# A change to a kernel

A Trainium2 kernel in Tile for eight cores. Each change is traced through the code before it is run; then its result is given, and at the end why.

## The inputs

From the reference program:

~~~python
kernel_name = 'mk_sandwich_d1_jaxref_r8_e9c993'
~~~

The reference program's inputs, by name, type and shape, before any split over the cores:

~~~text
L0_attn_x: bfloat16 [16, 512, 128]
L0_attn_wq_lat: bfloat16 [128, 32]
L0_attn_wk_lat: bfloat16 [128, 32]
L0_attn_wv_lat: bfloat16 [128, 32]
L0_attn_wq_heads: bfloat16 [32, 128]
L0_attn_wk_heads: bfloat16 [32, 128]
L0_attn_wv_heads: bfloat16 [32, 128]
L0_attn_w_proj: bfloat16 [128, 128]
L0_attn_b_proj: bfloat16 [128]
L0_ffn_Ws1: bfloat16 [128, 512]
L0_ffn_bs1: bfloat16 [512]
L0_ffn_Ws2: bfloat16 [256, 128]
L0_ffn_bs2: bfloat16 [128]
L0_ffn_We1: bfloat16 [12, 128, 768]
L0_ffn_be1: bfloat16 [12, 768]
L0_ffn_We2: bfloat16 [12, 384, 128]
L0_ffn_be2: bfloat16 [12, 128]
L0_ffn_Wr: bfloat16 [128, 12]
L0_ffn_br: bfloat16 [12]
~~~

## The kernel

This version passes the check below.

~~~python
import concourse.bass as bass
import concourse.tile as tile
from concourse import mybir
BF = mybir.dt.bfloat16
F16 = mybir.dt.float16
F32 = mybir.dt.float32
U32 = mybir.dt.uint32
I16 = mybir.dt.int16
ACTF = mybir.ActivationFunctionType
ALU = mybir.AluOpType
AX = mybir.AxisListType
RD = 4
NS = 1024
WIN = [min(512, NS // (r + 1)) for r in range(12)]
CAP = [320, 216, 170, 160, 148, 128, 112, 96, 88, 80, 72, 64]
ES = 768 + 384
ET = mybir.EngineType
def input_shard_spec():
    return {"L0_attn_x": (("core_a", "core_b", "hbm"), None, None)}
def kernel(tc, ins, outs):
    nc = tc.nc
    out = outs[0]
    V, G, S, T = nc.vector, nc.gpsimd, nc.scalar, nc.tensor
    SC = 1.0 / (8.0 ** 0.5)
    EPS = 1e-5
    with tc.sbuf_pool(name="const", bufs=1) as cp, tc.sbuf_pool(name="work", bufs=2) as wp, \
            tc.sbuf_pool(name="pp", bufs=5) as ppool, \
            tc.psum_pool(name="ps_m", bufs=2) as ps_m:
        cm_s, cm_y = tc.psum_pool(name="ps_s", bufs=2), tc.psum_pool(name="ps_y", bufs=1)
        ps_s, ps_y = cm_s.__enter__(), cm_y.__enter__()
        S.preload_act_table_set("natural_log_exp_and_others")
        x = cp.tile([128, 8, 128], BF, name="x")
        lat = cp.tile([128, 96], BF, name="lat")
        hd, hdv = cp.tile([64, 128], BF, name="hd"), cp.tile([32, 128], BF, name="hdv")
        hds = [hd, hd, hdv]
        xin = lambda b: ins["L0_attn_x"][b, :, :].rearrange("(h p t) c -> p h (t c)", h=2, t=2)
        xh = lambda b: x[:, 4 * b:4 * b + 4, :].rearrange("p (h t) c -> p h (t c)", h=2)
        nc.sync.dma_start(out=xh(0)[:, 0], in_=xin(0)[:, 0])
        ld = lambda e, i, n: (e.dma_start(out=lat[:, 32 * i:32 * i + 32], in_=ins[f"L0_attn_w{n}_lat"][:, :]),
                              e.dma_start(out=hd[32 * i:32 * i + 32, :] if i < 2 else hdv[:], in_=ins[f"L0_attn_w{n}_heads"][:, :]))
        ld(nc.scalar, 0, "q")
        ld(nc.sync, 1, "k")
        nc.sync.dma_start(out=xh(0)[:, 1], in_=xin(0)[:, 1])
        ld(nc.sync, 2, "v")
        nc.sync.dma_start(out=xh(1), in_=xin(1))
        wproj = cp.tile([128, 128], BF, name="wproj")
        nc.sync.dma_start(out=wproj[:], in_=ins["L0_attn_w_proj"][:, :])
        bproj = cp.tile([128, 128], BF, name="bproj")
        nc.sync.dma_start(out=bproj[:], in_=ins["L0_attn_b_proj"][:].rearrange("(o c) -> o c", o=1).broadcast_to([128, 128]))
        wraw = cp.tile([128, 524], BF, name="wraw")
        wall = cp.tile([128, 12, ES], BF, name="wall")
        wflat = wall[:].rearrange("p e h -> p (e h)")
        brow = cp.tile([128, 524], BF, name="brow")
        brs = [wp.tile([128, 8, 512], BF, name="Pw")[:].rearrange("p a b -> p (a b)")[:, 0:2304] for _ in range(2)]
        be = ins["L0_ffn_be1"][:, :].rearrange("(o e) h -> o e h", o=1)
        one = lambda a: a.rearrange("(o c) -> o c", o=1)
        nc.sync.dma_start(out=wraw[0:127, 0:512], in_=ins["L0_ffn_Ws1"][0:127, :])
        nc.sync.dma_start(out=wraw[0:127, 512:524], in_=ins["L0_ffn_Wr"][0:127, :])
        nc.sync.dma_start(out=wraw[127:128, 0:512], in_=one(ins["L0_ffn_bs1"][:]))
        nc.sync.dma_start(out=wraw[127:128, 512:524], in_=one(ins["L0_ffn_br"][:]))
        nc.sync.dma_start(out=wall[127:128, :, 0:768], in_=be)
        ws2 = cp.tile([128, 2, 128], BF, name="ws2")
        nc.sync.dma_start(out=ws2[:], in_=ins["L0_ffn_Ws2"][:, :].rearrange("(k p) d -> p k d", p=128))
        b2 = cp.tile([128, 128], BF, name="b2")
        gT = [cp.tile([128, 512], BF, name=f"gT{b}") for b in range(2)]
        for e in range(0, 12, 3):
            nc.sync.dma_start(out=wall[0:127, e:e + 3, 0:768],
                              in_=ins["L0_ffn_We1"][e:e + 3, 0:127, :].rearrange("e p h -> p e h"))
        for k in range(3):
            nc.sync.dma_start(out=wall[:, :, 768 + 128 * k:896 + 128 * k], in_=ins["L0_ffn_We2"][:, 128 * k:128 * k + 128, :].rearrange("e p d -> p e d"))
        identb = cp.tile([128, 128], BF, name="identb")
        ident = cp.tile([128, 128], F16, name="ident")
        ones = cp.tile([128, 128], BF, name="ones")
        tri = cp.tile([128, 128], BF, name="tri")
        mq = cp.tile([128, 8], F32, name="mq")
        epsc = cp.tile([128, 1], F32, name="epsc")
        nhalf = cp.tile([128, 8], F32, name="nhalf")
        onesj = cp.tile([128, 4, 32], BF, name="onesj")
        wpe = cp.tile([128, 128], BF, name="wpe")
        u32 = lambda ap: ap.bitcast(U32)
        vp, xg = [], []
        for b in range(2):
            vp.append(cp.tile([128, 4, 16, 32], BF, name=f"vp{b}"))
            xg.append(cp.tile([128, NS + 512], F16, name=f"xg{b}"))
        man = tc.manual_schedule(engines={ET.PE, ET.Activation, ET.DVE, ET.Pool})
        man.__enter__()
        V.memset(onesj[:], 0.0)
        V.memset(wpe[:], 0.0)
        G.memset(ones[:], 1.0)
        G.affine_select(out=identb[:], in_=ones[:], pattern=[[1, 128]], compare_op=ALU.is_equal, fill=0.0, base=0, channel_multiplier=-1)
        V.memset(epsc[:], EPS)
        V.memset(nhalf[:], -0.5)
        for j in range(4):
            V.memset(onesj[:, j, 8 * j:8 * j + 8], 1.0)
        V.memset(vp[0][:], 0.0)
        V.tensor_copy(out=ident[:], in_=identb[:])
        V.tensor_reduce(out=mq[:], in_=identb[:].rearrange("p (i j d) -> p j i d", i=2, j=8), axis=AX.XY, op=ALU.add)
        def warm(n):
            pm = ps_m.tile([128, 2, 128], F32, name="pm", tag="m")
            for _ in range(n):
                T.matmul(pm[:], lhsT=wpe[:], rhs=wpe[:].unsqueeze(1).broadcast_to([128, 2, 128]), start=True, stop=True)
        iota12 = cp.tile([128, 12], F32, name="iota12")
        iota_s = cp.tile([128, NS], F16, name="iota_s")
        info0 = cp.tile([128, 4], F32, name="info0")
        eoff = cp.tile([128, 12], F32, name="eoff")
        def late_consts():
            G.memset(u32(b2[:]), 0)
            nc.sync.dma_start(out=b2[0:12, :], in_=ins["L0_ffn_be2"][:, :])
            nc.sync.dma_start(out=b2[12:13, :], in_=one(ins["L0_ffn_bs2"][:]))
            G.memset(u32(brow[96:128, :]), 0)
            for t_ in brs:
                G.memset(u32(t_[96:128]), 0)
            G.memset(u32(vp[1][:].rearrange("p a b c -> p (a b c)")), 0)
            G.affine_select(out=tri[:], in_=ones[:], pattern=[[1, 128]], compare_op=ALU.is_gt, fill=0.0, base=0, channel_multiplier=-1)
            G.iota(iota12[:], pattern=[[1, 12]], base=0, channel_multiplier=0, allow_small_or_imprecise_dtypes=True)
            G.iota(iota_s[:], pattern=[[1, NS]], base=0, channel_multiplier=0, allow_small_or_imprecise_dtypes=True)
            G.iota(info0[:], pattern=[[128, 4]], base=0, channel_multiplier=1, allow_small_or_imprecise_dtypes=True)
            G.iota(eoff[:], pattern=[[ES, 12]], base=0, channel_multiplier=0, allow_small_or_imprecise_dtypes=True)
            for b in range(2):
                G.memset(u32(gT[b][:]), 0)
                G.memset(u32(xg[b][:, NS:]), 0)
            nc.sync.dma_start(out=brow[0:127, 0:512], in_=ins["L0_ffn_Ws1"][127:128, :].broadcast_to([127, 512]))
            nc.sync.dma_start(out=brow[0:127, 512:524], in_=ins["L0_ffn_Wr"][127:128, :].broadcast_to([127, 12]))
        ws1 = cp.tile([128, 524], F16, name="ws1")
        wall16 = wflat.bitcast(F16).rearrange("p (e h) -> p e h", e=12)
        def fold_weights():
            V.tensor_tensor(out=ws1[:], in0=wraw[:], in1=brow[:], op=ALU.subtract)
            for e in range(0, 12, 3):
                r3 = lambda a: a.rearrange("p (e h) -> p e h", e=3)
                br_ = brs[(e // 3) % 2]
                nc.sync.dma_start(out=r3(br_[0:127]), in_=ins["L0_ffn_We1"][e:e + 3, 127:128, :].rearrange("e p h -> p e h").broadcast_to([127, 3, 768]))
                yield
                V.tensor_tensor(out=wall16[:, e:e + 3, 0:768], in0=wall[:, e:e + 3, 0:768], in1=r3(br_), op=ALU.subtract)
        def drain(g):
            for _ in g:
                pass
        def ln_stats(src, n, tag, act=False):
            st = wp.tile([128, n, 6], F32, name="st", tag="st" + tag)
            mv = wp.tile([128, n, 2], F32, name="mv", tag="mv" + tag)
            rs = wp.tile([128, n], F32, name="rs", tag="rs" + tag)
            for t in range(n):
                V.bn_stats(out=st[:, t, :], in_=src(t))
            for t in range(n):
                V.bn_aggr(out=mv[:, t, :], in_=st[:, t, :])
            if act:
                S.activation(out=rs[:], in_=mv[:, :, 1], func=ACTF.Ln, bias=epsc[:])
                S.activation(out=rs[:], in_=rs[:], func=ACTF.Exp, scale=-0.5)
            else:
                V.tensor_scalar(out=rs[:], in0=mv[:, :, 1], scalar1=EPS, scalar2=None, op0=ALU.add)
                G.tensor_tensor(out=rs[:], in0=rs[:], in1=nhalf[:, 0:n], op=ALU.pow)
            return mv, rs
        def normalized(src, mv, rs, xn, t0, n):
            for t in range(n):
                V.tensor_scalar(out=xn[:, t0 + t, :], in0=src(t), scalar1=mv[:, t, 0:1], scalar2=rs[:, t:t + 1], op0=ALU.subtract, op1=ALU.mult)
        mine = cp.tile([128, 8, 128], BF, name="mine")
        x1 = cp.tile([128, 8, 128], F32, name="x1")
        wqkv = cp.tile([128, 384], F16, name="wqkv")
        def qkv_weights(i0, i1):
            rows = slice(32 * i0, 32 * i1)
            n = 32 * (i1 - i0)
            pt = ps_m.tile([96, 128], BF, name="pm", tag="m")
            T.transpose(pt[0:n], lat[:, rows], identb[:])
            latT = wp.tile([64, 128], BF, name="latT")
            warm(1)
            V.tensor_copy(out=latT[0:n], in_=pt[0:n])
            pw = ps_s.tile([128, 2, 512], F32, name="s_ps") if i0 == 0 else ps_m.tile([128, 1, 512], F32, name="pm", tag="m")
            for i in range(i1 - i0):
                T.matmul(pw[:, i, 0:128], lhsT=latT[32 * i:32 * i + 32, :], rhs=hds[i0 + i][32 * i:32 * i + 32, :], start=True, stop=True, tile_position=(32 * i, 0))
            S.copy(out=wqkv[:, 128 * i0:128 * i1].rearrange("p (a c) -> p a c", c=128), in_=pw[:, 0:i1 - i0, 0:128])
        def qkv(b, h, st):
            src = lambda t: x[:, 4 * b + 2 * h + t, :]
            first = b + h == 0
            mv, rs = ln_stats(src, 2, "a", act=(b == 0))
            yield
            xn = wp.tile([128, 2, 128], F16, name="xna")
            normalized(src, mv, rs, xn, 0, 2)
            yield
            pT = ps_m.tile([128, 2, 128], F16, name="pm", tag="m")
            for t in range(2):
                T.transpose(pT[:, t, :], xn[:, t, :], ident[:])
            xT = wp.tile([128, 256], F16, name="xTa")
            V.tensor_copy(out=xT[:].rearrange("c (p t) -> c p t", t=2), in_=pT[:].rearrange("c t p -> c p t"))
            yield
            if h == 0:
                st["qm"] = wp.tile([128, 8, 512], F16, name="qm")
                st["kT"] = wp.tile([128, 512], F16, name="kT")
            qs = slice(256 * h, 256 * h + 256)
            qm, kT = st["qm"], st["kT"]
            pq = ps_m.tile([128, 2, 256], F32, name="pm", tag="m")
            for i in range(2):
                T.matmul(pq[:, i, :], lhsT=wqkv[:, 128 * i:128 * i + 128], rhs=xT[:], start=True, stop=True)
            masks = (0, 1, 4, 5, 2, 3, 6, 7)
            if first:
                for j in masks[:2]:
                    S.activation(out=qm[:, j, qs], in_=pq[:, 0, :], func=ACTF.Copy, scale=mq[:, j:j + 1])
                masks = masks[2:]
            V.tensor_copy(out=kT[:, qs], in_=pq[:, 1, :])
            qT = wp.tile([128, 512], F16, name="qT", tag="qT")
            V.tensor_copy(out=qT[:, 0:256], in_=pq[:, 0, :])
            for j in masks:
                V.tensor_scalar(out=qm[:, j, qs], in0=qT[:, 0:256], scalar1=mq[:, j:j + 1], scalar2=None, op0=ALU.mult)
            yield
            pv = ps_m.tile([128, 2, 128], F32, name="pm", tag="m")
            for t in range(2):
                T.matmul(pv[:, t, :], lhsT=xT[:, 128 * t:128 * t + 128], rhs=wqkv[:, 256:384], start=True, stop=True)
            pv5 = pv[:].rearrange("p t (i j d) -> p t i j d", i=4, j=4)
            for j in range(4):
                V.tensor_copy(out=vp[b][:, 2 * h:2 * h + 2, j::4, 8 * j:8 * j + 8], in_=pv5[:, :, :, j, :])
        GROUPS = [[(j, 0, 256 * (j % 2), 0, 256) for j in jj] for jj in ((0, 1), (2, 3))]
        GROUPS += [[(j, 1, 128 * j, 128, 128) for j in range(4)]]
        GROUPS += [[(j, kb, 256 * kb, 256, 256) for kb in (0, 1)] for j in range(4)]
        GROUPS += [[(j, 2, 256 * (j % 2), 256, 256) for j in jj] for jj in ((0, 1), (2, 3))]
        GROUPS += [[(j, 3, 128 * j, 384, 128) for j in range(4)]]
        NG, NA = len(GROUPS), 3
        def s_mm(b, st, u):
            segs, sp = GROUPS[u // 2], u % 2
            s_ps = ps_s.tile([128, 2, 512], F32, name="s_ps")
            for (j, kb, co, q0, n) in segs:
                for s in range(2):
                    hs = slice(64 * s, 64 * s + 64)
                    T.matmul(s_ps[:, s, co:co + n], lhsT=st["kT"][hs, 128 * kb:128 * kb + 128],
                             rhs=st["qm"][hs, 4 * sp + j, q0:q0 + n], start=True, stop=True, tile_position=(64 * s, 0))
            st["s", u] = s_ps
        def softexp(b, st, u):
            segs = GROUPS[u // 2]
            P = ppool.tile([128, 2, 512], BF, name="P")
            S.activation(out=P[:], in_=st.pop(("s", u))[:], func=ACTF.Exp, scale=SC)
            kb = segs[0][1]
            v_ = None
            if kb in (1, 3) and len(segs) == 4:
                v_ = P[:].rearrange("p s (a q) -> p s a q", a=4)
                pat = [[0, 2], [0, 4], [1, 128]]
            elif segs[-1][1] == kb:
                v_ = P[:].rearrange("p s (a q) -> p s a q", a=2)[:, :, :, 0:128]
                pat = [[0, 2], [0, 2], [1, 128]]
            if v_ is not None:
                G.affine_select(out=v_, in_=v_, pattern=pat, compare_op=ALU.is_ge, fill=0.0, base=0, channel_multiplier=-1)
            st["p", u] = P
        def pv_mm(b, st, gi, den):
            h = int(gi >= NA)
            if gi in (0, NA) and not den:
                st["YD", h] = ps_y.tile([128, 2, 256], F32, name="YD", tag=f"YD{h}")
            dst = st["YD", h]
            first = bool(gi in (0, NA) and not den)
            last = bool(gi in (NA - 1, NG - 1) and den)
            Ps = [st["p", 2 * gi], st["p", 2 * gi + 1]]
            for si, (j, kb, co, q0, n) in enumerate(GROUPS[gi]):
                for i in range(4):
                    lh = onesj[:, j, :] if den else vp[b][:, kb, 4 * i + j, :]
                    T.matmul(dst[32 * i:32 * i + 32, den, q0 - 256 * h:q0 - 256 * h + n], lhsT=lh, rhs=Ps[i % 2][:, i // 2, co:co + n],
                             start=(first and si == 0), stop=(last and si == len(GROUPS[gi]) - 1), tile_position=(0, 32 * i), skip_group_check=True)
        def normalize(b, st, h):
            yd = st["YD", h]
            rec = wp.tile([128, 256], F32, name="rec")
            S.activation(out=rec[:], in_=yd[:, 1, :], func=ACTF.Ln)
            S.activation(out=rec[:], in_=rec[:], func=ACTF.Exp, scale=-1.0)
            yT = wp.tile([128, 256], BF, name="yT")
            V.tensor_tensor(out=yT[:], in0=yd[:, 0, :], in1=rec[:], op=ALU.mult)
            st["yT", h] = yT
        def post(b, st, h):
            yT = st["yT", h]
            pa = ps_m.tile([128, 2, 128], F32, name="pm", tag="m")
            T.matmul(pa[:], lhsT=identb[:], rhs=bproj[:].unsqueeze(1).broadcast_to([128, 2, 128]), start=True, stop=False, skip_group_check=True)
            for t in range(2):
                T.matmul(pa[:, t, :], lhsT=yT[:].rearrange("p (q t) -> p t q", t=2)[:, t, :], rhs=wproj[:], start=False, stop=(t == 1), skip_group_check=True)
            if h == 0:
                st["xn2"] = wp.tile([128, 4, 128], F16, name="xn2")
                st["xT2"] = wp.tile([128, 512], F16, name="xT2")
                st["mx"] = wp.tile([128, 4, 8], F32, name="mx")
                st["ix"] = wp.tile([128, 4, 8], U32, name="ix")
                st["sel2"] = wp.tile([128, 2, 4, 12], F32, name="sel2")
                st["sel"] = wp.tile([128, 4, 12], BF, name="sel")
            hs = slice(2 * h, 2 * h + 2)
            mv, rs = ln_stats(lambda t: pa[:, t, :], 2, "b")
            yield
            x1b = x1[:, 4 * b + 2 * h:4 * b + 2 * h + 2, :]
            for t in range(2):
                V.tensor_scalar(out=x1b[:, t, :], in0=pa[:, t, :], scalar1=mv[:, t, 0:1], scalar2=rs[:, t:t + 1], op0=ALU.subtract, op1=ALU.mult)
            V.tensor_tensor(out=x1b, in0=x1b, in1=x[:, 4 * b + 2 * h:4 * b + 2 * h + 2, :], op=ALU.add)
            mv, rs = ln_stats(lambda t: x1b[:, t, :], 2, "c")
            yield
            xn2, xT2 = st["xn2"], st["xT2"]
            normalized(lambda t: x1b[:, t, :], mv, rs, xn2, 2 * h, 2)
            V.memset(xn2[:, hs, 127:128], 1.0)
            yield
            pT = ps_m.tile([128, 2, 128], F16, name="pm", tag="m")
            for t in range(2):
                T.transpose(pT[:, t, :], xn2[:, 2 * h + t, :], ident[:])
            V.tensor_copy(out=xT2[:, 256 * h:256 * h + 256], in_=pT[:].rearrange("p t q -> p (t q)"))
            yield
            pl = ps_m.tile([128, 2, 12], F32, name="pm", tag="m")
            for t in range(2):
                c0 = 256 * h + 128 * t
                T.matmul(pl[:, t, :], lhsT=xT2[:, c0:c0 + 128], rhs=ws1[:, 512:524], start=True, stop=True)
            lg = wp.tile([128, 2, 12], F32, name="lg")
            V.tensor_copy(out=lg[:], in_=pl[:])
            mx, ix, sel2, sel = st["mx"], st["ix"], st["sel2"], st["sel"]
            for t in range(2):
                V.max(out=mx[:, 2 * h + t, :], in_=lg[:, t, :])
            for t in range(2):
                V.max_index(out=ix[:, 2 * h + t, :], in_max=mx[:, 2 * h + t, :], in_values=lg[:, t, :])
            ixf = wp.tile([128, 2, 2], F32, name="ixf")
            V.tensor_copy(out=ixf[:], in_=ix[:, hs, 0:2].rearrange("p t k -> p k t"))
            V.tensor_tensor(out=sel2[:, :, hs, :], in0=iota12[:].unsqueeze(1).unsqueeze(1).broadcast_to([128, 2, 2, 12]),
                            in1=ixf[:].unsqueeze(3).broadcast_to([128, 2, 2, 12]), op=ALU.is_equal)
            V.tensor_tensor(out=sel[:, hs, :], in0=sel2[:, 0, hs, :], in1=sel2[:, 1, hs, :], op=ALU.add)
        def route(b, st):
            mx, sel2, sel = st["mx"], st["sel2"], st["sel"]
            pc = ps_m.tile([128, 5, 12], F32, name="pm", tag="m")
            for t in range(4):
                T.matmul(pc[:, t + 1:5, :], lhsT=ones[:], rhs=sel[:, t, :].unsqueeze(1).broadcast_to([128, 4 - t, 12]), start=(t == 0), stop=False, skip_group_check=True)
            T.matmul(pc[:, 0:4, :], lhsT=tri[:], rhs=sel[:], start=False, stop=True, skip_group_check=True)
            cnt = wp.tile([128, 5, 12], F32, name="cnt")
            V.tensor_copy(out=cnt[:], in_=pc[:])
            key = wp.tile([128, 12], F32, name="key")
            V.scalar_tensor_tensor(out=key[:], in0=cnt[:, 4, :], scalar=16.0, in1=iota12[:], op0=ALU.mult, op1=ALU.subtract)
            q12 = [128, 12, 12]
            cm = wp.tile([128, 2, 12, 12], F32, name="cm")
            V.tensor_tensor(out=cm[:, 0], in0=key[:].unsqueeze(1).broadcast_to(q12), in1=key[:].unsqueeze(2).broadcast_to(q12), op=ALU.is_gt)
            V.tensor_tensor(out=cm[:, 1], in0=cm[:, 0], in1=cnt[:, 4, :].unsqueeze(1).broadcast_to(q12), op=ALU.mult)
            ro = wp.tile([128, 2, 12], F32, name="ro")
            V.tensor_reduce(out=ro[:], in_=cm[:], axis=AX.X, op=ALU.add)
            posE = wp.tile([128, 4, 12], F32, name="posE")
            V.tensor_tensor(out=posE[:], in0=cnt[:, 0:4, :], in1=ro[:, 1, :].unsqueeze(1).broadcast_to([128, 4, 12]), op=ALU.add)
            pp_ = wp.tile([128, 2, 4, 12], F32, name="pp_")
            V.tensor_tensor(out=pp_[:], in0=sel2[:], in1=posE[:].unsqueeze(1).broadcast_to([128, 2, 4, 12]), op=ALU.mult)
            pos = wp.tile([128, 2, 4], F32, name="pos")
            V.tensor_reduce(out=pos[:], in_=pp_[:], axis=AX.X, op=ALU.add)
            st["pos"] = pos
            yield
            vals = wp.tile([128, 2, 12], F32, name="vals")
            V.tensor_copy(out=vals[:, 0], in_=eoff[:])
            V.tensor_copy(out=vals[:, 1], in_=ro[:, 1])
            R = wp.tile([128, 12, 12], F32, name="R")
            V.tensor_tensor(out=R[:], in0=iota12[:].unsqueeze(2).broadcast_to(q12), in1=ro[:, 0, :].unsqueeze(1).broadcast_to(q12), op=ALU.is_equal)
            Rv = wp.tile([128, 2, 12, 12], F32, name="Rv", bufs=1)
            for k in range(2):
                V.tensor_tensor(out=Rv[:, k], in0=R[:], in1=vals[:, k, :].unsqueeze(1).broadcast_to(q12), op=ALU.mult)
            regs = wp.tile([128, 2, 12], F32, name="regs")
            V.tensor_reduce(out=regs[:], in_=Rv[:], axis=AX.X, op=ALU.add)
            ri = wp.tile([128, 2, 16], I16, name="ri")
            V.tensor_copy(out=ri[:, :, 0:12], in_=regs[:])
            st["ri"] = ri
            yield
            dlt = wp.tile([128, 4], F32, name="dlt")
            V.tensor_tensor(out=dlt[:], in0=mx[:, :, 1], in1=mx[:, :, 0], op=ALU.subtract)
            w2 = wp.tile([128, 2, 4], F32, name="w2")
            S.activation(out=dlt[:], in_=dlt[:], func=ACTF.Tanh, scale=0.5 / 1.5)
            G.tensor_scalar(out=w2[:, 0, :], in0=dlt[:], scalar1=-0.5, scalar2=0.5, op0=ALU.mult, op1=ALU.add)
            G.tensor_scalar(out=w2[:, 1, :], in0=dlt[:], scalar1=0.5, scalar2=0.5, op0=ALU.mult, op1=ALU.add)
            gt2 = wp.tile([128, 2, 4, 12], F32, name="gt2")
            G.tensor_tensor(out=gt2[:], in0=sel2[:], in1=w2[:].unsqueeze(3).broadcast_to([128, 2, 4, 12]), op=ALU.mult)
            gate = wp.tile([128, 4, 13], BF, name="gate")
            G.memset(gate[:, :, 12:13], 1.0)
            G.tensor_tensor(out=gate[:, :, 0:12], in0=gt2[:, 0], in1=gt2[:, 1], op=ALU.add)
            info = wp.tile([128, 4, 2, 2], F16, name="info")
            for k in range(2):
                G.tensor_copy(out=info[:, :, k, 0], in_=info0[:])
                G.tensor_copy(out=info[:, :, k, 1], in_=w2[:, k, :])
            st["info"], st["gate"] = info, gate
        def onehots(b, pos):
            P = wp.tile([128, 4, 2, NS], F16, name="Poh", bufs=1)
            for t in range(4):
                for k in range(2):
                    V.tensor_scalar(out=P[:, t, k, :], in0=iota_s[:], scalar1=pos[:, k, t:t + 1], scalar2=None, op0=ALU.is_equal)
            return P
        def dispatch(b, st):
            P, xn2 = st["P"], st["xn2"]
            for h in range(2):
                px = ps_m.tile([128, 512], F32, name="pm", tag="m")
                for t in range(4):
                    for k in range(2):
                        T.matmul(px[:], lhsT=xn2[:, t, :], rhs=P[:, t, k, 512 * h:512 * h + 512], start=(t + k == 0), stop=(t == 3 and k == 1))
                    yield
                (V.tensor_copy if h == 0 else S.copy)(out=xg[b][:, 512 * h:512 * h + 512], in_=px[:])
            info = st["info"]
            pi = ps_m.tile([128, 8, 2], F32, name="pm", tag="m")
            for blk in range(8):
                for t in range(4):
                    for k in range(2):
                        T.matmul(pi[:, blk, :], lhsT=P[:, t, k, 128 * blk:128 * blk + 128], rhs=info[:, t, k, :], start=(t + k == 0), stop=(t == 3 and k == 1))
            sinfo = wp.tile([128, 8, 2], F32, name="sinfo")
            V.tensor_copy(out=sinfo[:], in_=pi[:])
            st["si"] = sinfo
        def scatter(b, sinfo):
            Pw = wp.tile([128, 8, 512], BF, name="Pw")
            for blk in range(8):
                V.tensor_scalar(out=Pw[:, blk, :], in0=iota_s[:, 0:512], scalar1=sinfo[:, blk, 0:1], scalar2=sinfo[:, blk, 1:2], op0=ALU.is_equal, op1=ALU.mult)
            return Pw
        def geglu(dst, nch, W, wa, wg, rhs, via_act=False):
            per = max(1, min(nch, 512 // W))
            for c0 in range(0, nch, per):
                n = min(per, nch - c0)
                hg = ps_f.tile([128, 512], F32, name="h", tag="h", bufs=4)
                ha = ps_f.tile([128, 512], F32, name="h", tag="h", bufs=4)
                for w_, h_ in ((wg, hg), (wa, ha)):
                    for c in range(n):
                        T.matmul(h_[:, W * c:W * c + W], lhsT=w_(c0 + c), rhs=rhs, start=True, stop=True)
                gel = wp.tile([128, 512], BF, name="gel", bufs=3)
                S.activation(out=gel[:, 0:n * W], in_=hg[:, 0:n * W], func=ACTF.Gelu)
                if via_act:
                    hb = wp.tile([128, 512], BF, name="hb", tag="qT")
                    S.copy(out=hb[:, 0:n * W], in_=ha[:, 0:n * W])
                    ha = hb
                V.tensor_tensor(out=dst[:, c0:c0 + n, 0:W], in0=ha[:, 0:n * W].rearrange("p (c w) -> p c w", c=n),
                                in1=gel[:, 0:n * W].rearrange("p (c w) -> p c w", c=n), op=ALU.mult)
        def shared(b, xT2):
            acts = wp.tile([128, 2, 512], BF, name="acts")
            geglu(acts, 2, 512, lambda c: ws1[:, 128 * c:128 * c + 128], lambda c: ws1[:, 256 + 128 * c:384 + 128 * c], xT2[:], via_act=(b == 0))
            return acts
        def fetch(b, ri):
            ws = {}
            _, wd = nc.values_load_multi_w_load_instructions(ri[0:1, 0, RD:12], engines=[ET.SP], min_val=0, max_val=11 * ES, skip_runtime_bounds_check_because="argsort of 12 expert counts")
            for r in range(RD, 12):
                ws[r] = wp.tile([128, ES], BF, name=f"wsort{r}", bufs=1)
                nc.sync.dma_start(out=ws[r][:], in_=wflat[:, bass.ds(wd[r - RD], ES)])
            return ws
        def experts(b, st, wsort, acts):
            ri = st["ri"]
            yg = wp.tile([128, NS + 512], BF, name="yg")
            why = "argsort of 12 expert counts; starts are sums of counts"
            _, wo = nc.values_load_multi_w_load_instructions(ri[0:1, 0, 0:RD], engines=[ET.PE], min_val=0, max_val=11 * ES, skip_runtime_bounds_check_because=why)
            _, so = nc.values_load_multi_w_load_instructions(ri[0:1, 1, 0:12], engines=[ET.PE], min_val=0, max_val=NS, skip_runtime_bounds_check_because=why)
            _, sv = nc.values_load_multi_w_load_instructions(ri[0:1, 1, 0:12], engines=[ET.Activation], min_val=0, max_val=NS, skip_runtime_bounds_check_because=why)
            w16 = wflat.bitcast(F16)
            ups = {}
            def up(r):
                act = wp.tile([128, 3, 512], BF, name="act", bufs=3)
                if r < RD:
                    w1 = lambda c: w16[:, bass.ds(wo[r] + 128 * c, 128)]
                    w2_ = lambda c: wflat[:, bass.ds(wo[r] + 768 + 128 * c, 128)]
                else:
                    ws_ = wsort[r][:]
                    w1 = lambda c: ws_.bitcast(F16)[:, 128 * c:128 * c + 128]
                    w2_ = lambda c: ws_[:, 768 + 128 * c:896 + 128 * c]
                geglu(act, 3, CAP[r], w1, lambda c: w1(3 + c), xg[b][:, bass.ds(so[r], CAP[r])], via_act=(b == 0))
                ups[r] = act, w2_
            def down(r):
                act, w2_ = ups.pop(r)
                W = CAP[r]
                py = ps_f.tile([128, 512], F32, name="y", tag="y", bufs=2)
                for c in range(3):
                    T.matmul(py[:, 0:W], lhsT=w2_(c), rhs=act[:, c, 0:W], start=(c == 0), stop=(c == 2))
                S.copy(out=yg[:, bass.ds(sv[r], W)], in_=py[:, 0:W])
            cpool = (lambda shape, dt: ps_f.tile(shape, dt, name="y", tag="y", bufs=2)) if b == 0 else (lambda shape, dt: ps_m.tile(shape, dt, name="pm", tag="m"))
            gate = st["gate"]
            ys = wp.tile([128, 8, 128], BF, name="ys")
            Pw = scatter(b, st["si"])
            def opened():
                pg = cpool([13, 512], BF)
                for t in range(4):
                    T.transpose(pg[:, 128 * t:128 * t + 128], gate[:, t, :], identb[:])
                V.tensor_copy(out=gT[b][0:13, :], in_=pg[:])
                po = cpool([128, 4, 128], F32)
                for t in range(4):
                    ts = slice(128 * t, 128 * t + 128)
                    T.matmul(po[:, t, :], lhsT=gT[b][:, ts], rhs=b2[:], start=(t == 0), stop=False, skip_group_check=True)
                    for c in range(2):
                        T.matmul(po[:, t, :], lhsT=acts[:, c, ts], rhs=ws2[:, c, :], start=False, stop=False, skip_group_check=True)
                return po
            def slots(po, b0, b1):
                pt_ = cpool([128, 8, 128], BF)
                for blk in range(b0, b1):
                    T.transpose(pt_[:, blk, :], yg[:, 128 * blk:128 * blk + 128], identb[:])
                S.copy(out=ys[:, b0:b1, :], in_=pt_[:, b0:b1, :])
                for t in range(4):
                    for blk in range(b0, b1):
                        T.matmul(po[:, t, :], lhsT=Pw[:, blk, 128 * t:128 * t + 128], rhs=ys[:, blk, :], start=False, stop=(t == 3 and blk == 7), skip_group_check=True)
            po = opened() if b else None
            up(0)
            for r in range(12):
                if r < 11:
                    up(r + 1)
                down(r)
                if b and r == 8:
                    slots(po, 0, 6)
            if b:
                slots(po, 6, 8)
            else:
                po = opened()
                slots(po, 0, 8)
            mv, rs = ln_stats(lambda t: po[:, t, :], 4, "d")
            fin = wp.tile([128, 4, 128], F32, name="fin", bufs=1)
            if b == 0:
                nm = wp.tile([128, 4], F32, name="nm")
                G.tensor_tensor(out=nm[:], in0=mv[:, :, 0], in1=rs[:], op=ALU.mult)
                G.tensor_scalar(out=nm[:], in0=nm[:], scalar1=-1.0, scalar2=0.0, op0=ALU.mult, op1=ALU.add)
                for t in range(4):
                    S.activation(out=fin[:, t, :], in_=po[:, t, :], func=ACTF.Identity, scale=rs[:, t:t + 1], bias=nm[:, t:t + 1])
                G.tensor_tensor(out=mine[:, 0:4, :], in0=fin[:], in1=x1[:, 0:4, :], op=ALU.add)
            else:
                for t in range(4):
                    V.tensor_scalar(out=fin[:, t, :], in0=po[:, t, :], scalar1=mv[:, t, 0:1], scalar2=rs[:, t:t + 1], op0=ALU.subtract, op1=ALU.mult)
                V.tensor_tensor(out=mine[:, 4:8, :], in0=fin[:], in1=x1[:, 4:8, :], op=ALU.add)
        st0, st1 = {}, {}
        gens = {"A0": qkv(0, 0, st0), "B0": qkv(0, 1, st0), "A1": qkv(1, 0, st1), "B1": qkv(1, 1, st1),
                "pA0": post(0, st0, 0), "pB0": post(0, st0, 1), "pA1": post(1, st1, 0), "pB1": post(1, st1, 1),
                "r0": route(0, st0), "r1": route(1, st1), "f": fold_weights(), "d0": dispatch(0, st0)}
        go = lambda *names: [next(gens[n], None) for n in names]
        go("A0")
        warm(9)
        qkv_weights(0, 2)
        go("A0")
        warm(1)
        go("A0")
        warm(2)
        go("A0")
        warm(2)
        s_mm(0, st0, 0)
        s_mm(0, st0, 1)
        go("B0")
        qkv_weights(2, 3)
        go("A0", "B0", "B0")
        late_consts()
        def attn(b, st, s0, nxt=None):
            def ahead(u):
                if u < 2 * NG:
                    s_mm(b, st, u)
                elif nxt is not None:
                    s_mm(1 - b, nxt, u - 2 * NG)
            for u in range(2 * NG):
                hs = hooks.get(s0 + u, ())
                go(*[f for f in hs if isinstance(f, str)])
                softexp(b, st, u)
                for f in hs:
                    if not isinstance(f, str):
                        f()
                ahead(u + 2)
                if u >= 2:
                    pv_mm(b, st, u // 2 - 1, u % 2)
        def last0():
            for den in range(2):
                pv_mm(0, st0, NG - 1, den)
            normalize(0, st0, 1)
            warm(2)
        def hot0():
            st0["P"] = onehots(0, st0["pos"])
        hooks = {2: ["B0"], 4: ["B0"], 3: ["A1"], 5: ["A1"], 7: ["A1"], 8: [lambda: normalize(0, st0, 0), lambda: warm(2), "A1"], 9: ["A1"], 10: ["B1", "f", "f"], 11: ["pA0"], 12: ["B1"],
                 13: ["pA0", "f"], 14: ["B1"], 15: ["pA0", "B1"], 16: ["B1"], 17: ["pA0"], 18: ["f"], 19: ["pA0"], 20: ["f"],
                 21: [last0], 23: ["pB0"], 25: ["pB0"], 27: ["pB0"], 28: [lambda: normalize(1, st1, 0), lambda: warm(2)], 29: ["pB0"], 30: ["pA1"], 31: ["pB0"],
                 32: ["pA1"], 33: ["r0"], 34: ["pA1"], 36: [hot0], 38: ["d0"], 39: ["d0"]}
        attn(0, st0, 0, st1)
        attn(1, st1, 2 * NG)
        for den in range(2):
            pv_mm(1, st1, NG - 1, den)
        normalize(1, st1, 1)
        man.__exit__(None, None, None)
        cm_y.__exit__(None, None, None)
        cm_s.__exit__(None, None, None)
        ofl = out[:, :, :].rearrange("(r b) (h p t) c -> b h p r (t c)", b=2, h=2, t=2)
        with tc.psum_pool(name="ps_f", bufs=1, reuse_waits="tile") as ps_f:
            for n in ("r0", "d0", "f", "pA1", "pB1"):
                drain(gens[n])
            go("r1")
            st1["P"] = onehots(1, st1["pos"])
            drain(gens["r1"])
            drain(dispatch(1, st1))
            for b, st in ((0, st0), (1, st1)):
                acts = shared(b, st["xT2"])
                ws = fetch(b, st["ri"])
                experts(b, st, ws, acts)
        every = cp.tile([128, 2, 8, 512], BF, name="every")
        with tc.collective(replica_groups=[list(range(8))], shared_outs=[every[:]], sems=2) as cc:
            for b in range(2):
                cc.remote_dma_broadcast_einops(every[:, b], mine[:, 4 * b:4 * b + 4, :].rearrange("p a c -> p (a c)"), remote_sem=cc.sems[b], repeat="R p f -> S p R f")
            for b in range(2):
                cc.wait_inc(cc.sems[b], 16, acquire=[every[:, b]])
        for b in range(2):
            for h in range(2):
                (nc.sync if h == 0 else nc.scalar).dma_start(out=ofl[b, h], in_=every[:, b, :, 256 * h:256 * h + 256])
~~~

## The check

Each version is built for the chip and then run in the instruction-level simulator with its race detector on. The run must end, and the outputs must be finite and agree with the reference within bounds. A version can fail by a data race, a semaphore race, a deadlock, NaN or inf, wrong values, a read of memory that it has not written, or a refusal by the build. The simulator fills memory that was never written with NaN and refuses most reads of bytes that still belong to an earlier tile. Tile gives a tile its slot at its first write; tiles of one tag take their slots in the order in which the code first writes them, while other ready work may be reordered; a deadlock over slots is found when the kernel is built. The race detector takes semaphore waits and drains, with what follows from them, as order. Queue order serves between TensorE's matmuls and transposes, except in the row-tile case below; on another engine it does not order a compute instruction's write after an earlier compute instruction's read, whatever the distance. It also counts as data races, when nothing orders them, two engines on one PSUM bank and 32-partition quadrant, reads included; two matmuls from different row tiles of one tiling mode into one bank and quadrant; and two Pool instructions in which different Q7 cores both read or both write the same 16 partitions, the cores being counted from each operand's start partition. A wait on an engine's compute instruction covers its earlier compute instructions. Most reads of SBUF or PSUM bytes last written under another tensor's name are refused, padding included.

## Change 1, to the kernel above

~~~diff
--- before.py
+++ after.py
@@ -43,10 +43,10 @@
         nc.sync.dma_start(out=xh(0)[:, 1], in_=xin(0)[:, 1])
         ld(nc.sync, 2, "v")
         nc.sync.dma_start(out=xh(1), in_=xin(1))
-        wproj = cp.tile([128, 128], BF, name="wproj")
-        nc.sync.dma_start(out=wproj[:], in_=ins["L0_attn_w_proj"][:, :])
-        bproj = cp.tile([128, 128], BF, name="bproj")
-        nc.sync.dma_start(out=bproj[:], in_=ins["L0_attn_b_proj"][:].rearrange("(o c) -> o c", o=1).broadcast_to([128, 128]))
+        wraw2 = cp.tile([128, 128], BF, name="wraw2")
+        nc.sync.dma_start(out=wraw2[:], in_=ins["L0_attn_w_proj"][:, :])
+        braw = cp.tile([128, 128], BF, name="braw")
+        nc.sync.dma_start(out=braw[:], in_=ins["L0_attn_b_proj"][:].rearrange("(o c) -> o c", o=1).broadcast_to([128, 128]))
         wraw = cp.tile([128, 524], BF, name="wraw")
         wall = cp.tile([128, 12, ES], BF, name="wall")
         wflat = wall[:].rearrange("p e h -> p (e h)")
@@ -80,9 +80,9 @@
         u32 = lambda ap: ap.bitcast(U32)
         vp, xg = [], []
         for b in range(2):
-            vp.append(cp.tile([128, 4, 16, 32], BF, name=f"vp{b}"))
+            vp.append(cp.tile([128, 4, 4, 160], BF, name=f"vp{b}"))
             xg.append(cp.tile([128, NS + 512], F16, name=f"xg{b}"))
-        man = tc.manual_schedule(engines={ET.PE, ET.Activation, ET.DVE, ET.Pool})
+        man = tc.manual_schedule(engines={ET.PE, ET.Activation, ET.DVE})
         man.__enter__()
         V.memset(onesj[:], 0.0)
         V.memset(wpe[:], 0.0)
@@ -129,8 +129,14 @@
                 r3 = lambda a: a.rearrange("p (e h) -> p e h", e=3)
                 br_ = brs[(e // 3) % 2]
                 nc.sync.dma_start(out=r3(br_[0:127]), in_=ins["L0_ffn_We1"][e:e + 3, 127:128, :].rearrange("e p h -> p e h").broadcast_to([127, 3, 768]))
-                yield
-                V.tensor_tensor(out=wall16[:, e:e + 3, 0:768], in0=wall[:, e:e + 3, 0:768], in1=r3(br_), op=ALU.subtract)
+                if e == 0:
+                    for f in range(3):
+                        for c in range(0, 768, 256):
+                            G.tensor_tensor(out=wall16[:, f, c:c + 256], in0=wall[:, f, c:c + 256], in1=br_[:, 768 * f + c:768 * f + c + 256], op=ALU.subtract)
+                else:
+                    yield
+                    V.tensor_tensor(out=wall16[:, e:e + 3, 0:768], in0=wall[:, e:e + 3, 0:768], in1=r3(br_), op=ALU.subtract)
+            yield
         def drain(g):
             for _ in g:
                 pass
@@ -161,16 +167,15 @@
             pt = ps_m.tile([96, 128], BF, name="pm", tag="m")
             T.transpose(pt[0:n], lat[:, rows], identb[:])
             latT = wp.tile([64, 128], BF, name="latT")
-            warm(1)
             V.tensor_copy(out=latT[0:n], in_=pt[0:n])
             pw = ps_s.tile([128, 2, 512], F32, name="s_ps") if i0 == 0 else ps_m.tile([128, 1, 512], F32, name="pm", tag="m")
             for i in range(i1 - i0):
                 T.matmul(pw[:, i, 0:128], lhsT=latT[32 * i:32 * i + 32, :], rhs=hds[i0 + i][32 * i:32 * i + 32, :], start=True, stop=True, tile_position=(32 * i, 0))
-            S.copy(out=wqkv[:, 128 * i0:128 * i1].rearrange("p (a c) -> p a c", c=128), in_=pw[:, 0:i1 - i0, 0:128])
+            (S.copy if i0 == 0 else V.tensor_copy)(out=wqkv[:, 128 * i0:128 * i1].rearrange("p (a c) -> p a c", c=128), in_=pw[:, 0:i1 - i0, 0:128])
         def qkv(b, h, st):
             src = lambda t: x[:, 4 * b + 2 * h + t, :]
             first = b + h == 0
-            mv, rs = ln_stats(src, 2, "a", act=(b == 0))
+            mv, rs = ln_stats(src, 2, "a", act=first)
             yield
             xn = wp.tile([128, 2, 128], F16, name="xna")
             normalized(src, mv, rs, xn, 0, 2)
@@ -203,9 +208,8 @@
             pv = ps_m.tile([128, 2, 128], F32, name="pm", tag="m")
             for t in range(2):
                 T.matmul(pv[:, t, :], lhsT=xT[:, 128 * t:128 * t + 128], rhs=wqkv[:, 256:384], start=True, stop=True)
-            pv5 = pv[:].rearrange("p t (i j d) -> p t i j d", i=4, j=4)
-            for j in range(4):
-                V.tensor_copy(out=vp[b][:, 2 * h:2 * h + 2, j::4, 8 * j:8 * j + 8], in_=pv5[:, :, :, j, :])
+            V.tensor_copy(out=vp[b][:, 2 * h:2 * h + 2, :, :].rearrange("p t i (j e) -> p (t i) j e", e=40)[:, :, :, 0:8],
+                          in_=pv[:].rearrange("p t (i j d) -> p (t i) j d", i=4, j=4))
         GROUPS = [[(j, 0, 256 * (j % 2), 0, 256) for j in jj] for jj in ((0, 1), (2, 3))]
         GROUPS += [[(j, 1, 128 * j, 128, 128) for j in range(4)]]
         GROUPS += [[(j, kb, 256 * kb, 256, 256) for kb in (0, 1)] for j in range(4)]
@@ -246,7 +250,7 @@
             Ps = [st["p", 2 * gi], st["p", 2 * gi + 1]]
             for si, (j, kb, co, q0, n) in enumerate(GROUPS[gi]):
                 for i in range(4):
-                    lh = onesj[:, j, :] if den else vp[b][:, kb, 4 * i + j, :]
+                    lh = onesj[:, j, :] if den else vp[b][:, kb, i, 32 * j:32 * j + 32]
                     T.matmul(dst[32 * i:32 * i + 32, den, q0 - 256 * h:q0 - 256 * h + n], lhsT=lh, rhs=Ps[i % 2][:, i // 2, co:co + n],
                              start=(first and si == 0), stop=(last and si == len(GROUPS[gi]) - 1), tile_position=(0, 32 * i), skip_group_check=True)
         def normalize(b, st, h):
@@ -254,13 +258,20 @@
             rec = wp.tile([128, 256], F32, name="rec")
             S.activation(out=rec[:], in_=yd[:, 1, :], func=ACTF.Ln)
             S.activation(out=rec[:], in_=rec[:], func=ACTF.Exp, scale=-1.0)
-            yT = wp.tile([128, 256], BF, name="yT")
+            yT = wp.tile([128, 256], F16, name="yT")
             V.tensor_tensor(out=yT[:], in0=yd[:, 0, :], in1=rec[:], op=ALU.mult)
             st["yT", h] = yT
+        wproj, bproj = cp.tile([128, 128], F16, name="wproj"), cp.tile([128, 128], F16, name="bproj")
+        def center_proj():
+            for raw, dst in ((wraw2, wproj), (braw, bproj)):
+                m = wp.tile([128, 1], F32, name="cmean", bufs=2)
+                V.tensor_reduce(out=m[:], in_=raw[:], axis=AX.X, op=ALU.add)
+                V.tensor_scalar(out=m[:], in0=m[:], scalar1=1.0 / 128, scalar2=None, op0=ALU.mult)
+                V.tensor_scalar(out=dst[:], in0=raw[:], scalar1=m[:], scalar2=None, op0=ALU.subtract)
         def post(b, st, h):
             yT = st["yT", h]
             pa = ps_m.tile([128, 2, 128], F32, name="pm", tag="m")
-            T.matmul(pa[:], lhsT=identb[:], rhs=bproj[:].unsqueeze(1).broadcast_to([128, 2, 128]), start=True, stop=False, skip_group_check=True)
+            T.matmul(pa[:], lhsT=ident[:], rhs=bproj[:].unsqueeze(1).broadcast_to([128, 2, 128]), start=True, stop=False, skip_group_check=True)
             for t in range(2):
                 T.matmul(pa[:, t, :], lhsT=yT[:].rearrange("p (q t) -> p t q", t=2)[:, t, :], rhs=wproj[:], start=False, stop=(t == 1), skip_group_check=True)
             if h == 0:
@@ -275,8 +286,7 @@
             yield
             x1b = x1[:, 4 * b + 2 * h:4 * b + 2 * h + 2, :]
             for t in range(2):
-                V.tensor_scalar(out=x1b[:, t, :], in0=pa[:, t, :], scalar1=mv[:, t, 0:1], scalar2=rs[:, t:t + 1], op0=ALU.subtract, op1=ALU.mult)
-            V.tensor_tensor(out=x1b, in0=x1b, in1=x[:, 4 * b + 2 * h:4 * b + 2 * h + 2, :], op=ALU.add)
+                V.scalar_tensor_tensor(out=x1b[:, t, :], in0=pa[:, t, :], scalar=rs[:, t:t + 1], in1=x[:, 4 * b + 2 * h + t, :], op0=ALU.mult, op1=ALU.add)
             mv, rs = ln_stats(lambda t: x1b[:, t, :], 2, "c")
             yield
             xn2, xT2 = st["xn2"], st["xT2"]
@@ -498,20 +508,11 @@
                 "r0": route(0, st0), "r1": route(1, st1), "f": fold_weights(), "d0": dispatch(0, st0)}
         go = lambda *names: [next(gens[n], None) for n in names]
         go("A0")
-        warm(9)
+        warm(11)
         qkv_weights(0, 2)
-        go("A0")
-        warm(1)
-        go("A0")
-        warm(2)
-        go("A0")
-        warm(2)
+        go("A0", "A0", "B0", "A0")
         s_mm(0, st0, 0)
         s_mm(0, st0, 1)
-        go("B0")
-        qkv_weights(2, 3)
-        go("A0", "B0", "B0")
-        late_consts()
         def attn(b, st, s0, nxt=None):
             def ahead(u):
                 if u < 2 * NG:
@@ -535,10 +536,11 @@
             warm(2)
         def hot0():
             st0["P"] = onehots(0, st0["pos"])
-        hooks = {2: ["B0"], 4: ["B0"], 3: ["A1"], 5: ["A1"], 7: ["A1"], 8: [lambda: normalize(0, st0, 0), lambda: warm(2), "A1"], 9: ["A1"], 10: ["B1", "f", "f"], 11: ["pA0"], 12: ["B1"],
-                 13: ["pA0", "f"], 14: ["B1"], 15: ["pA0", "B1"], 16: ["B1"], 17: ["pA0"], 18: ["f"], 19: ["pA0"], 20: ["f"],
-                 21: [last0], 23: ["pB0"], 25: ["pB0"], 27: ["pB0"], 28: [lambda: normalize(1, st1, 0), lambda: warm(2)], 29: ["pB0"], 30: ["pA1"], 31: ["pB0"],
-                 32: ["pA1"], 33: ["r0"], 34: ["pA1"], 36: [hot0], 38: ["d0"], 39: ["d0"]}
+        hooks = {0: [lambda: qkv_weights(2, 3), lambda: go("A0", "B0", "B0"), late_consts], 2: ["B0"], 4: ["B0"], 3: ["A1"], 5: ["A1"], 7: ["A1"],
+                 8: [lambda: normalize(0, st0, 0), lambda: warm(2)], 9: ["A1", center_proj], 10: ["A1"], 11: ["pA0"], 12: ["B1"], 13: ["pA0"], 14: ["B1"], 15: ["pA0", "f"], 16: ["B1"],
+                 17: ["B1", "B1"], 18: ["pA0"], 19: ["pA0"], 20: ["f"],
+                 21: [last0], 23: ["pB0"], 24: ["f"], 25: ["pB0"], 27: ["pB0"], 28: [lambda: normalize(1, st1, 0), lambda: warm(2)], 29: ["pB0"], 30: ["pA1"], 31: ["pB0"],
+                 32: ["pA1"], 33: ["r0"], 34: ["pA1"], 35: ["f"], 36: [hot0], 38: ["d0"], 39: ["d0"]}
         attn(0, st0, 0, st1)
         attn(1, st1, 2 * NG)
         for den in range(2):
~~~

### Trace

1. Hunks in order.
 - `wproj`/`bproj` loads become `wraw2`/`braw` (BF, same shapes).
 - `vp` goes from `[128, 4, 16, 32]` to `[128, 4, 4, 160]`; Pool leaves `manual_schedule`.
 - `fold_weights` does experts 0–2 as nine `G.tensor_tensor`; a final `yield` is added.
 - `qkv_weights` loses `warm(1)`, and its second copy moves to Vector in the call `qkv_weights(2, 3)`; only A0 takes the ScalarE statistics.
 - One copy fills `vp`; `pv_mm` reads `vp[b][:, kb, i, 32 * j:32 * j + 32]`.
 - `yT`, `wproj`, `bproj` become F16; `center_proj` is new, with tag `cmean`.
 - `post` uses `ident` and drops the mean subtraction.
 - Prologue and `hooks` are rearranged.

2. Space. Each `vp` grows from 4096 to 5120 bytes, and the F16 `wproj`/`bproj` add 512, so a sum is due, each tile rounded to 32 bytes.
 - Const: inputs through `braw` 3264, `wraw` and `brow` 2112, `wall` 27648, `ws2`, `b2`, `gT` 2816, small constants 1632, `vp` 10240, `xg` 6144, iotas and offsets 2208, `ws1` 1056, `mine`, `x1`, `wqkv` 6912, new weights 512, `every` 16384. Sum 80928.
 - Work: `Pw`, `qm`, `Poh` at 16384 each, `wsort` 18432, `act` 9216, `yg` 6144, `acts` and `ys` 4096 each, `gel` 3072, and about 27.3 KB of the remaining small tags. Sum 121536, `cmean` included.
 - `pp`: 5 × 2048 = 10240.
 - Total 212704 against about 212,800. It fits, by about 100 bytes. PSUM is unchanged: 2 + 4 + 2 banks.

3. Does the new `vp` layout place V as before? The copy's view splits 160 into `(j e)` with e=40, so head j lands at 40j..40j+7. The reader takes 32j..32j+31, in which the offset is 8j. For j=0 that is 0..7; for j=3, 120..127 inside 96..127, offset 24. Head 2's data (80..87) lies outside 96..127. The other columns are zero from `V.memset(vp[0][:], 0.0)` or the Pool memset of `vp[1]`. Both merges `(t i)` have uniform strides (640 = 4 × 160; 128 = 4 × 32). One PSUM input and a bf16 SBUF output are legal on VectorE.

4. Is dropping the mean sound? `wproj` rows lie on input channels and its free axis is the output; `center_proj` subtracts each row's free-axis mean. `bproj` has the same row in every partition and is centred likewise. Each row of `pa` then has mean zero up to F16 rounding, so `pa * rs + x` equals the old result; the variance is unaffected. `scalar_tensor_tensor` takes one PSUM tensor, one SBUF tensor and an F32 pointer scalar. `ident`, `yT`, `wproj` and `bproj` are all F16, so operand types match. The writers precede the readers: `center_proj` at hook 9, the first `pA0` at hook 11, Vector to PE by a tracked dependence.

5. Generator counts, since a missed stage would lose work.
 - A0: one, then three in `go("A0", "A0", "B0", "A0")`, and the fifth at hook 0. B0: one, two at hook 0, then 2 and 4.
 - A1: 3, 5, 7, 9, 10. B1: 12, 14, 16, 17, 17. `pA0`: 11, 13, 15, 18, 19. All five stages each.
 - `s_mm(0, ., 6)` first needs B0's q at u=4; B0's stage 4 runs at hook 2. `pv_mm` first reads `vp[0]` at u=2, and A0's copy is at hook 0. `s_mm(1, ., 0)` is issued at u=18, after A1's q and k at 9. Batch 1's unit 6 is issued at step 24, after B1's at 17.

6. `f`: the first call at 15 makes `ws1`, DMAs `brs[0]`, issues the Pool subtractions, DMAs `brs[1]` and stops. 20 subtracts experts 3–5 and refills `brs[0]`; 24 does 6–8; 35 does 9–11 and meets the extra yield. Logits first need `ws1` at 19. The refill is a write after Pool's reads on one tracked tile, so the DMA waits for Pool.

7. Are the Pool subtractions legal and ordered? They touch SBUF only; elements are two bytes in and out, in place, at equal addresses; slices such as `768 * f + c` reach 2304 at the end. Do Q7 cores conflict? `G.memset(u32(t_[96:128]), 0)` starts at 96, so cores 0–1 write rows that cores 6–7 later read in the subtraction. The Trainium skill warns that consecutive Pool instructions are no barrier between cores. Between them stands the DMA into `br_[0:127]`, which overlaps rows 96–126 and waits for the memset, and the subtraction waits for the DMA; this chain closes it. No other Pool instruction writes those rows of the `brs` tiles with shifted cores.

8. Does an unmanaged Pool open a slot cycle? Pool's first writes (`w2`, `gt2`, `gate`, `info`, `nm`) use tags of their own; its affine selects and the `pow` modify tiles already written. The dependences follow code order, and the manual engines keep that order.

9. Prologue slots. `pw` takes one `s_ps` slot, `s_mm` 0 and 1 take the next two, the latter after `S.copy` frees it. At hook 0 `softexp(0)` comes first, then `qkv_weights(2, 3)` takes two `ps_m` slots whose earlier readers are already issued. A0's `xT` is read for V before B0 writes its own, in another of the two slots. The two row tiles of `pw` remain in separate banks (`i` steps 512 F32). Removing `warm(1)` takes away no reader. `pa`, from 11, is last read at 13, with no `ps_m` tile between.

10. B0's `rs` now takes the `pow` path that batch 1 used; `nhalf` is written beforehand.

11. No fault follows. The riskiest new access is the Pool subtraction reading `br_` row 127, closed by the intervening DMA and its waits. The thin margin is space, about 100 bytes. The forecast is a pass.

Verdict before the run: it passes the check (chance of passing: 83 in 100).

### Result

The version passed the check.

## Why change 1 passed

A near version read memory that it had not written, or went out of bounds:

~~~text
concourse.bass_interp.WorkerFailure: Worker process crashed during simulation: 1 (exit code 1), 2 (exit code 1), 3 (exit code 1), 4 (exit code 1), 5 (exit code 1), 6 (exit code 1), 7 (exit code 1), 8 (exit code 1)
Worker 1 raised RuntimeError: Attempt to read data for sbuf tensor ws1_184 (id: 38) accessed memory that's uninitialized
(The other workers' errors are in this exception's `raised`, and on stderr.)
~~~

From that version to this one:

~~~diff
--- before.py
+++ after.py
@@ -538,8 +538,8 @@
             st0["P"] = onehots(0, st0["pos"])
         hooks = {0: [lambda: qkv_weights(2, 3), lambda: go("A0", "B0", "B0"), late_consts], 2: ["B0"], 4: ["B0"], 3: ["A1"], 5: ["A1"], 7: ["A1"],
-                 8: [lambda: normalize(0, st0, 0), lambda: warm(2)], 9: ["A1", center_proj], 10: ["A1"], 11: ["pA0"], 12: ["B1"], 13: ["pA0"], 14: ["B1"], 15: ["pA0"], 16: ["B1"],
-                 17: ["B1", "B1"], 18: ["pA0"], 19: ["pA0"], 20: ["f", "f"],
+                 8: [lambda: normalize(0, st0, 0), lambda: warm(2)], 9: ["A1", center_proj], 10: ["A1"], 11: ["pA0"], 12: ["B1"], 13: ["pA0"], 14: ["B1"], 15: ["pA0", "f"], 16: ["B1"],
+                 17: ["B1", "B1"], 18: ["pA0"], 19: ["pA0"], 20: ["f"],
                  21: [last0], 23: ["pB0"], 24: ["f"], 25: ["pB0"], 27: ["pB0"], 28: [lambda: normalize(1, st1, 0), lambda: warm(2)], 29: ["pB0"], 30: ["pA1"], 31: ["pB0"],
-                 32: ["pA1"], 33: ["r0"], 34: ["pA1"], 36: [hot0], 38: ["d0"], 39: ["d0"]}
+                 32: ["pA1"], 33: ["r0"], 34: ["pA1"], 35: ["f"], 36: [hot0], 38: ["d0"], 39: ["d0"]}
         attn(0, st0, 0, st1)
         attn(1, st1, 2 * NG)
~~~

The narrow place is the first write of `ws1`. It is written only in `fold_weights`, by `V.tensor_tensor(out=ws1[:], in0=wraw[:], in1=brow[:], op=ALU.subtract)`, which runs at the first `"f"`. Its first reader is the router matmul of `post`, `rhs=ws1[:, 512:524]`, in the fifth stage. `pA0` is called at hooks 11, 13, 15, 18 and 19, so that matmul is issued at 19. Here `15: ["pA0", "f"]` issues the subtraction four steps earlier, and Tile then has a write for the matmul to wait on.

The near version called `pA0` at the same hooks, but its first `"f"` stood in `20: ["f", "f"]`. The matmul was thus issued at 19 with no earlier write of `ws1`, and a write traced later cannot be a dependence of it. The message names `ws1_184` and uninitialized memory; it names no instruction, but by the issue order the matmul at 19 is the only read of `ws1` before its first write at 20. The rule comes from the code's issue order and from the message.

Space was also close: 80928 + 121536 + 10240 = 212704 bytes of about 212,800. What a chip does with either version is not run.

The trace in hindsight. The forecast was right. Step 6 decided it: "makes `ws1`" at 15 and "Logits first need `ws1` at 19". Step 11 instead ranked the `br_` row 127 read as the riskiest access; the near run points to `ws1`.

Step 8 is incomplete and so false: "Pool's first writes (`w2`, `gt2`, `gate`, `info`, `nm`) use tags of their own". Pool also first writes the two `brs` tiles in `late_consts`, whose tag `Pw` is shared with `scatter`. They are the first two tiles of a two-slot tag, so no wait arises there. The same step's "its affine selects and the `pow` modify tiles already written" is also too broad: two affine selects first write `identb` and `tri`, which are constant tiles with a slot each, so no wait arises there either.

The other counts hold, including the sum of step 2 and the hook counts of step 5. The pass settles for the build the space margin and the slot order with Pool unmanaged.

To carry over. When a change moves generator calls between hooks, count the stages and check that the first write of each shared tile (`ws1` here) is issued before the stage that first reads it, since Tile only orders a read after writes already traced.
